# A change to a kernel

A Trainium2 kernel in Tile for eight cores. Each change is traced through the code before it is run; then its result is given, and at the end why.

## The inputs

From the reference program:

~~~python
kernel_name = 'mk_conv_attn_hybrid_d2_conv_nhwc256_r2_672dbb'
~~~

The reference program's inputs, by name, type and shape, before any split over the cores:

~~~text
x: bfloat16 [4, 32, 32, 128]
L0_conv_v_w: bfloat16 [128, 256]
L0_conv_v_b: bfloat16 [256]
L0_conv_qd_w: bfloat16 [128, 144]
L0_conv_qd_b: bfloat16 [144]
L0_conv_qs_w: bfloat16 [128, 72]
L0_conv_qw_w: bfloat16 [128, 72]
L0_conv_qw_b: bfloat16 [72]
L0_conv_out_w: bfloat16 [256, 128]
L0_conv_out_b: bfloat16 [128]
L0_conv_prior: bfloat16 [1, 1, 1, 1, 9, 2]
L0_conv_dscale: bfloat16 [1, 1, 1, 8, 1, 1]
L1_attn_W_x: bfloat16 [256, 128]
L1_attn_b_x: bfloat16 [256]
L1_attn_W_slice: bfloat16 [32, 32]
L1_attn_b_slice: bfloat16 [32]
L1_attn_W_temp: bfloat16 [1, 32]
L1_attn_b_temp: bfloat16 [1]
L1_attn_W_out: bfloat16 [128, 256]
L1_attn_b_out: bfloat16 [128]
L1_ffn_Wr: bfloat16 [128, 8]
L1_ffn_br: bfloat16 [8]
L1_ffn_ln_g: bfloat16 [8, 128]
L1_ffn_ln_b: bfloat16 [8, 128]
L1_ffn_W1: bfloat16 [8, 128, 512]
L1_ffn_b1: bfloat16 [8, 512]
L1_ffn_W2: bfloat16 [8, 512, 128]
L1_ffn_b2: bfloat16 [8, 128]
~~~

## The kernel

This version passes the check below. Parts that the changes do not touch are left out, as marked.

~~~python
import numpy as np
import ml_dtypes
import concourse.bass as bass
from concourse import mybir
F32 = mybir.dt.float32
BF = mybir.dt.bfloat16
F16 = mybir.dt.float16
U16 = mybir.dt.uint16
U32 = mybir.dt.uint32
A = mybir.AluOpType
AF = mybir.ActivationFunctionType
AX = mybir.AxisListType
TBL = 1 + 34 * 17
FRONT = 640
MAGIC = 12582912.0
LNL = float(np.log(-np.log(np.float32(1e-6))))
def input_shard_spec():
    return {"x": (("core_a", "core_b"), None, None, None)}
def _consts():
    ident = np.eye(128, dtype=np.float32)
    block = np.kron(np.eye(4), np.ones((32, 32))).astype(np.float32)
    gm = np.kron(np.eye(32), np.full((4, 4), 0.25)).astype(np.float32)
# ... lines 23 to 51 left out
class _Ordered:
    on = False
    def __init__(self, tc, eng):
        self._tc, self._eng, self._own = tc, eng, False
    def __getattr__(self, name):
        f = getattr(self._eng, name)
        if not (_Ordered.on or self._own) or name in ("partition_id", "snap"):
            return f
        def call(*a, **k):
            return self._tc.keep_in_program_order(f(*a, **k))
        return call
def kernel(tc, ins, outs):
    nc = tc.nc
    _Ordered.on = False
    V, S, T, Q = (_Ordered(tc, e) for e in (nc.vector, nc.scalar, nc.tensor, nc.sync))
    P = nc.gpsimd
# ... lines 68 to 75 left out
    with (
        tc.sbuf_pool(name="sb", bufs=1) as sb,
        tc.sbuf_pool(name="p2", bufs=1) as p2,
        tc.sbuf_pool(name="rot", bufs=2) as rot,
        tc.tile_pool(name="dr", bufs=1, space=bass.MemoryType.DRAM) as dr,
    ):
        p1_open = tc.sbuf_pool(name="p1", bufs=1)
        p1 = p1_open.__enter__()
# ... lines 84 to 86 left out
        K = tc.keep_in_program_order
        def bank(shape, dtype=F32):
            cnt[0] += 1
            return psp.tile(shape, dtype, name=f"pb{cnt[0]}", tag="pb")
# ... lines 91 to 96 left out
        xf = p1.tile([128, 8, 128], BF, name="xf")
        xo = sb.tile([128, 4, 128], BF, name="xo")
        cb = sb.tile([128, 400], BF, name="cb")
        c32 = sb.tile([128, 256], F32, name="c32")
        c16 = sb.tile([72, 72], F16, name="c16")
        tbl = p1.tile([72, 2, 512], F32, name="tbl")
        qdw = p1.tile([128, 144], BF, name="qdw")
        qsw = p1.tile([128, 72], BF, name="qsw")
        qww = p1.tile([128, 72], BF, name="qww")
        vw = p1.tile([128, 256], BF, name="vw")
        prs = p1.tile([9, 2], BF, name="prs")
        dsc = p1.tile([8, 1], BF, name="dsc")
        qb = p1.tile([72, 3], BF, name="qb")
        ows = sb.tile([128, 4, 128], BF, name="ows")
        vbr = p1.tile([8, 32], BF, name="vbr")
        w1 = p2.tile([128, 8, 512], BF, name="w1")
        w2 = sb.tile([128, 8, 4, 128], BF, name="w2")
# ... lines 114 to 121 left out
        P.dma_start(out=prs[:], in_=ins["L0_conv_prior"].rearrange("a b c d k t -> (a b c d k) t"))
        P.dma_start(out=dsc[:], in_=ins["L0_conv_dscale"].rearrange("a b c g d e -> (a b c g) (d e)"))
        P.dma_start(out=qb[:, 0:2], in_=ins["L0_conv_qd_b"].rearrange("(a b) -> a b", b=2))
        P.dma_start(out=qb[:, 2:3], in_=ins["L0_conv_qw_b"].rearrange("(a b) -> a b", b=1))
# ... lines 126 to 129 left out
        P.dma_start(out=vbr[:], in_=ins["L0_conv_v_b"].rearrange("(g c) -> g c", c=32))
        spr = p2.tile([128, 9, 128], BF, name="spr")
# ... lines 132 to 135 left out
        wxn = p2.tile([128, 2, 128], BF, name="wxn")
        nc.sync.dma_start(out=wxn[:], in_=ins["L1_attn_W_x"].rearrange("(a p) c -> p a c", p=128))
        won = p2.tile([128, 256], BF, name="won")
        nc.sync.dma_start(out=won[:], in_=ins["L1_attn_W_out"][:, :])
        wsn = p2.tile([32, 4, 32], BF, name="wsn")
# ... lines 141 to 143 left out
        bvr = p2.tile([4, 128], BF, name="bvr")
# ... lines 145 to 153 left out
        btB = p2.tile([128, 1], BF, name="btB")
        nc.sync.dma_start(out=btB[:], in_=ins["L1_attn_b_temp"][:].partition_broadcast(128))
        obr = sb.tile([1, 2, 128], BF, name="obr")
        nc.sync.dma_start(out=obr[:, 0], in_=ins["L0_conv_out_b"].rearrange("(o c) -> o c", o=1))
        nc.sync.dma_start(out=obr[:, 1], in_=ins["L1_attn_b_out"].rearrange("(o c) -> o c", o=1))
        bxB = p2.tile([128, 256], BF, name="bxB")
        nc.sync.dma_start(out=bxB[:], in_=ins["L1_attn_b_x"][:].partition_broadcast(128))
        wr = p2.tile([128, 8], BF, name="wr")
        nc.sync.dma_start(out=wr[:], in_=ins["L1_ffn_Wr"][:, :])
        brB = sb.tile([128, 8], BF, name="brB")
        nc.sync.dma_start(out=brB[:], in_=ins["L1_ffn_br"][:].partition_broadcast(128))
        fv = p2.tile([8, 2, 128], BF, name="fv")
        nc.sync.dma_start(out=fv[:, 0], in_=ins["L1_ffn_ln_g"][:, :])
        nc.sync.dma_start(out=fv[:, 1], in_=ins["L1_ffn_ln_b"][:, :])
        b1r = p2.tile([1, 8, 512], BF, name="b1r")
        nc.sync.dma_start(out=b1r[:], in_=ins["L1_ffn_b1"][:, :].unsqueeze(0))
        dh = p2.tile([128, 256], BF, name="dh")
        nc.sync.dma_start(out=dh[:], in_=dh_d[:, :])
        b2n = sb.tile([8, 128], BF, name="b2n")
        nc.sync.dma_start(out=b2n[:], in_=ins["L1_ffn_b2"][:, :])
        bxr = sb.tile([1, 256], BF, name="bxr")
        nc.sync.dma_start(out=bxr[:], in_=ins["L1_attn_b_x"].rearrange("(o c) -> o c", o=1))
        one = sb.tile([1, 128], BF, name="one")
        P.memset(one[:], 1.0)
        cns = sb.tile([128, 2], F32, name="cns")
        P.memset(cns[:, 0:1], 0.8)
        P.memset(cns[:, 1:2], 0.9)
        xe = p2.tile([128, 4, 128], F32, name="xe")
        xeb = p2.tile([128, 4, 128], BF, name="xeb")
        P.memset(xe[:, :, 127:128], 1.0)
# ... lines 184 to 189 left out
        mh = sb.tile([128, 4], F32, name="mh")
        P.memset(mh[:], -0.5)
        def rsqrt(out, var, eps):
            n = out.shape[-1]
            V.tensor_scalar(out=out, in0=var, scalar1=eps, scalar2=None, op0=A.add)
            P.tensor_tensor(out=out, in0=out, in1=mh[:, 0:n], op=A.pow)
        xT = bank([128, 1024], BF)
# ... lines 197 to 201 left out
        st = sb.tile([128, 2, 6], F32, name="st")
        for i in range(2):
            V.bn_stats(out=st[:, i], in_=xT[:, i * 512 : i * 512 + 512])
        mv = sb.tile([128, 2], F32, name="mv")
        V.bn_aggr(out=mv[:], in_=st[:])
        m2 = sb.tile([128, 2], F32, name="m2")
        V.tensor_copy(out=m2[:, 0:1], in_=mv[:, 0:1])
# ... lines 209 to 213 left out
        gs = sb.tile([128, 4], F32, name="gs")
        V.tensor_copy(out=gs[:, 0:2], in_=gp[:])
# ... lines 216 to 218 left out
        V.tensor_scalar(out=gs[:, 3:4], in0=gs[:, 2:3], scalar1=-1.0, scalar2=0.0, op0=A.mult, op1=A.max)
        rstd = sb.tile([128, 1], F32, name="rstd")
        rsqrt(rstd[:], gs[:, 3:4], 1e-5)
        nmr = sb.tile([128, 1], F32, name="nmr")
# ... lines 223 to 225 left out
        xno = p1.tile([128, 512], BF, name="xno")
        V.tensor_scalar(out=xno[:], in0=xoT[:], scalar1=rstd[:], scalar2=nmr[:], op0=A.mult, op1=A.add)
        xn = p1.tile([128, 1024], BF, name="xn")
        S.activation(out=xn[:], in_=xT[:], func=AF.Identity, scale=rstd[:], bias=nmr[:])
# ... lines 230 to 233 left out
        pvf = sb.tile([72, 4], F32, name="pvf")
        V.tensor_tensor(out=pvf[:, 0:2], in0=pvp[:, 0:2], in1=qb[:, 0:2], op=A.add)
        V.tensor_copy(out=pvf[:, 2:3], in_=pvp[:, 2:3])
        V.tensor_copy(out=pvf[:, 3:4], in_=qb[:, 2:3])
# ... lines 238 to 244 left out
        ft = lambda nm, dt=F32: p1.tile([72, 2, 256], dt, name=nm)
        sig, wgt = ft("sig"), ft("wgt", BF)
        for th in range(2):
# ... lines 248 to 250 left out
        for th in range(2):
# ... lines 252 to 260 left out
        vb = sb.tile([128, 4], F32, name="vb")
# ... lines 262 to 266 left out
        vt = sb.tile([128, FRONT + 4 * TBL, 2], BF, name="vt")
# ... lines 268 to 289 left out
        idt = p1.tile([72, 2, 16, 4, 16], F16, name="idt")
        wc = p1.tile([72, 2, 2, 256, 2], BF, name="wc")
        wdr = dr.tile([2, 8, 2, 9, 512], BF, name="wdr")
        w36 = p2.tile([128, 2, 512], BF, name="w36")
        P.memset(w36[:].rearrange("p a b -> p (a b)").bitcast(F32), 0.0)
        idx = sb.tile([128, 2, 4, 9, 16], U16, name="idx")
        w16 = lambda ap: ap.rearrange("p (h l) -> p h l", l=16)
        def prepare_a(th):
            h = lambda t_: t_[:, th]
            for pq, i, u, m in ((p_y, 1, uy, 6.0), (p_x, 0, ux, 3.0)):
                c = slice(th * 256, th * 256 + 256)
                V.scalar_tensor_tensor(
                    out=h(u), in0=pq[:, c], scalar=pvf[:, i : i + 1], in1=h(sig), op0=A.add, op1=A.mult
                )
                V.scalar_tensor_tensor(out=h(u), in0=h(u), scalar=m, in1=tbl[:, i, c], op0=A.mult, op1=A.add)
            V.tensor_scalar(out=h(uy), in0=h(uy), scalar1=0.0, scalar2=33.0, op0=A.max, op1=A.min)
            V.tensor_scalar(out=h(ux), in0=h(ux), scalar1=0.5, scalar2=17.0, op0=A.max, op1=A.min)
            V.tensor_scalar(out=h(fl), in0=h(uy), scalar1=-0.5, scalar2=MAGIC, op0=A.add, op1=A.add)
            V.tensor_scalar(out=h(ex), in0=h(ux), scalar1=MAGIC, scalar2=-MAGIC, op0=A.add, op1=A.add)
            V.tensor_scalar(out=h(ey), in0=h(fl), scalar1=-MAGIC, scalar2=0.0, op0=A.add, op1=A.max)
            V.tensor_tensor(out=h(dx), in0=h(ux), in1=h(ex), op=A.subtract)
            S.activation(out=h(ax), in_=h(dx), func=AF.Abs, scale=2.0)
        def send_weights(th):
            for cx in range(2):
                Q.dma_start(
                    out=w36[cx * 18 : cx * 18 + 18, th],
                    in_=wc[th * 54 : th * 54 + 18, th, cx].rearrange("p a b -> p (a b)"),
                )
            for cx in range(2):
                Q.dma_start(
                    out=wdr[th, :, cx].rearrange("g k n -> g k n"),
                    in_=wc[:, th, cx].rearrange("p a b -> p (a b)"),
                )
        def prepare_b(th):
            h = lambda t_: t_[:, th]
            V.tensor_scalar(out=h(ty), in0=h(ey), scalar1=17.0, scalar2=None, op0=A.mult)
            V.tensor_scalar(out=h(ty1), in0=h(ey), scalar1=17.0, scalar2=-1.0, op0=A.mult, op1=A.add)
            V.tensor_tensor(out=idt[:, th, :, 0], in0=w16(h(ex)), in1=w16(h(ty)), op=A.add)
            V.scalar_tensor_tensor(out=h(ox), in0=h(dx), scalar=0.0, in1=h(ex), op0=A.is_gt, op1=A.add)
            S.copy(out=idt[:, th, :, 1], in_=idt[:, th, :, 0])
            V.tensor_tensor(out=h(fy), in0=h(uy), in1=h(ey), op=A.subtract)
            V.tensor_tensor(out=idt[:, th, :, 2], in0=w16(h(ox)), in1=w16(h(ty1)), op=A.add)
            S.copy(out=idt[:, th, :, 3], in_=idt[:, th, :, 2])
            V.tensor_tensor(out=h(wj1), in0=h(fy), in1=h(wgt), op=A.mult)
            V.tensor_tensor(out=h(wj0), in0=h(wgt), in1=h(wj1), op=A.subtract)
            wjs = (wj0, wj1)
            for jj in (1, 0):
                V.tensor_tensor(out=wc[:, th, 1, :, jj], in0=h(ax), in1=h(wjs[jj]), op=A.mult)
            for jj in (1, 0):
                V.tensor_tensor(out=wc[:, th, 0, :, jj], in0=h(wjs[jj]), in1=wc[:, th, 1, :, jj], op=A.subtract)
            if th == 0:
                send_weights(0)
        def prepare_c(th):
            for h0 in (0, 8):
                ib = bank([128, 8, 4, 2, 9], F16)
                for q in range(8):
                    for gs in range(2):
                        T.transpose(
                            ib[gs * 64 : gs * 64 + 64, q].rearrange("p a b c -> p (a b c)"),
                            idt[:, th, h0 + q].rearrange("p a b -> p (a b)"),
                            c16[:],
                        )
                for gs in range(2):
                    pr = slice(gs * 64, gs * 64 + 64)
                    o_ = idx[pr, th, :, :, h0 : h0 + 8]
                    i_ = ib[pr, :, :, gs, :].rearrange("p h s k -> p s k h")
                    if gs or th:
                        S.copy(out=o_, in_=i_)
                    else:
                        V.tensor_copy(out=o_, in_=i_)
        wreps = {}
        def spread(th, s_):
            wreps[th, s_] = wrep = rot.tile([128, 9, 512], BF, name="wrep", bufs=5)
            if s_ == th * 3:
                return
            src = wdr[th, 2 * s_ : 2 * s_ + 2].rearrange("g c k n -> (g c) k n")
            for c in range(3):
                k3 = slice(c * 3, c * 3 + 3)
                Q.dma_start(out=wrep[:, k3], in_=src[:, k3].unsqueeze(1).to_broadcast([4, 32, 3, 512]))
        def spread_pe(th, k):
            wb = bank([128, 512])
            T.matmul(wb[:], lhsT=spr[:, k], rhs=w36[:, th], start=True, stop=True)
            S.copy(out=wreps[th, th * 3][:, k], in_=wb[:])
        prepare_a(0)
        prepare_b(0)
        prepare_c(0)
        for o_ in (Q, S, T, V):
            o_._own = True
        for s_ in range(3):
            spread(0, s_)
        wtl = p2.tile([128, 2, 32], BF, name="wtl")
        wsp = bank([128, 36], BF)
        T.transpose(wsp[:, 0:32], wsn[:].rearrange("p a b -> p (a b)"), idb[0:32, 0:32])
        T.transpose(wsp[:, 32:36], bvr[:], idb[0:4, 0:4])
        wtp = bank([128, 4, 128], BF)
        for hf in range(2):
            T.transpose(wtp[:, hf], wxn[:, hf], idb)
            T.transpose(wtp[:, 2 + hf], won[:, hf * 128 : hf * 128 + 128], idb)
        fvp = bank([128, 2, 8], BF)
        for i in range(2):
            T.transpose(fvp[:, i], fv[:, i], idb[0:8, 0:8])
        prepare_a(1)
        wtT = p2.tile([128, 4, 128], BF, name="wtT")
        fvT = p2.tile([128, 2, 8], F32, name="fvT")
        bv = p2.tile([128, 4], BF, name="bv")
        V.tensor_copy(out=bv[:], in_=wsp[:, 32:36])
        wsT = p2.tile([128, 32], BF, name="wsT")
        V.tensor_copy(out=wsT[:], in_=wsp[:, 0:32])
        V.tensor_copy(out=fvT[:], in_=fvp[:])
        bvf = p2.tile([128, 4], F32, name="bvf")
        V.tensor_copy(out=bvf[:, 0:3], in_=bv[:, 1:4])
        V.tensor_copy(out=bvf[:, 3:4], in_=btB[:])
        S.copy(out=wtT[:], in_=wtp[:])
        for k in range(9):
            spread_pe(0, k)
        bd = p2.tile([128, 2, 4, 32], BF, name="bd")
        V.tensor_tensor(
            out=bd[:, 0], in0=wsT[:].unsqueeze(1).to_broadcast([128, 4, 32]),
            in1=bm.rearrange("p (a b) -> p a b", b=32), op=A.mult,
        )
        V.tensor_scalar(
            out=bd[:, 1].rearrange("p a b -> p (a b)"), in0=bm, scalar1=bvf[:, 2:3], scalar2=None, op0=A.mult
        )
        prepare_b(1)
        send_weights(1)
        spread(0, 3)
        spread(1, 3)
        wcp = bank([128, 2, 2, 128])
        for hf in range(2):
            for i in range(2):
                T.matmul(
                    wcp[:, hf, i], lhsT=wxn[:, hf], rhs=bd[:, i].rearrange("p a b -> p (a b)"),
                    start=True, stop=True,
                )
        blp = bank([128, 2, 2])
        for i in range(2):
            T.matmul(blp[:, i], lhsT=bd[:, i].rearrange("p a b -> p (a b)"), rhs=bv[:, 0:2], start=True, stop=True)
        prepare_c(1)
        wcs = p2.tile([128, 2, 2, 128], BF, name="wcs")
        S.copy(out=wcs[:], in_=wcp[:])
        bl = p2.tile([128, 2, 2], F32, name="bl")
        blx = p2.tile([128, 4, 2], F32, name="blx")
        def biases():
            V.tensor_scalar(out=bl[:, 0], in0=blp[:, 0], scalar1=bvf[:, 1:2], scalar2=-LNL, op0=A.add, op1=A.add)
            V.tensor_scalar(out=bl[:, 1], in0=blp[:, 1], scalar1=bvf[:, 3:4], scalar2=None, op0=A.add)
            for i, (m, a) in enumerate(((-1.0, -0.4), (-1.0, 0.4), (1.0, 0.5), (1.0, 0.4))):
                V.tensor_scalar(out=blx[:, i], in0=bl[:, 1], scalar1=m, scalar2=a, op0=A.mult, op1=A.add)
        ids = p2.tile([128, 8], BF, name="ids")
        P.memset(ids[:], 0.0)
        scr = p2.tile([128, 8], BF, name="scr")
        V.tensor_copy(out=scr[:, 0:1], in_=ids[:, bass.ds(oth, 1)])
        _Ordered.on = True
        p1_open.__exit__(None, None, None)
        late_open = tc.sbuf_pool(name="late", bufs=1, reuse_waits="tile")
        sb = late_open.__enter__()
        tt = sb.tile([128, 4, 128], F32, name="tt")
        lnT = sb.tile([128, 2, 256], BF, name="lnT")
        eT = sb.tile([128, 2, 2, 256], BF, name="eT")
        nmx = sb.tile([128, 2, 2], F32, name="nmx")
        sums = sb.tile([128, 2, 2], F32, name="sums")
        m20 = sb.tile([128, 2, 128], F32, name="m20")
        f0 = sb.tile([128, 2], F32, name="f0")
        zx0 = sb.tile([128, 2], F32, name="zx0")
        own = sb.tile([128, 2, 2, 2], F32, name="own")
        msg = sb.tile([128, 264], U16, name="msg")
        vtu = vt[:].rearrange("p a b -> p (a b)").bitcast(U32)
        def stats(src, nm, ts):
            s6 = sb.tile([128, 4, 6], F32, name="s6" + nm)
            ag = sb.tile([128, 4, 2], F32, name="ag" + nm)
            for t in ts:
                V.bn_stats(out=s6[:, t], in_=src[:, t])
            for t in ts:
                V.bn_aggr(out=ag[:, t], in_=s6[:, t])
            return ag
        gats, accs = {}, {}
        def gather(th, s_):
            gats[th, s_] = G = rot.tile([128, 2304], U32, name="G", bufs=4)
            base = FRONT + s_ * TBL
            ix = idx[:, th, s_].rearrange("p a b -> p (a b)")
            for c in range(3):
                P.indirect_copy(
                    G[:, c * 768 : c * 768 + 768], vtu[:, base : base + TBL], ix[:, c * 48 : c * 48 + 48], True
                )
        def weigh(th, s_, c):
            if s_ == 0 and c == 0:
                accs[th] = acc = psp.tile([128, 2, 128], F32, name=f"acc{th}", tag="acc", bufs=2)
                for t in range(2):
                    T.matmul(
                        acc[:, t], lhsT=one[:], rhs=obr[:, 0], start=(t == 0), stop=False, skip_group_check=True
                    )
                for t in range(2):
                    T.matmul(
                        acc[:, t], lhsT=idb, rhs=xo[:, th * 2 + t], start=False, stop=False, skip_group_check=True
                    )
            gb = gats[th, s_][:].bitcast(BF)
            wf = wreps[th, s_][:].rearrange("p a b -> p (a b)")
            cs = slice(c * 1536, c * 1536 + 1536)
            (P if (th, s_, c) == (1, 3, 2) else V).tensor_tensor(out=gb[:, cs], in0=gb[:, cs], in1=wf[:, cs], op=A.mult)
            gj = gb.rearrange("p (n j) -> p n j", j=2)
            for k in range(c * 3, c * 3 + 3):
                for t in range(2):
                    c0 = k * 256 + t * 128
                    for jj in range(2):
                        T.matmul(
                            accs[th][:, t], lhsT=gj[:, c0 : c0 + 128, jj], rhs=ows[:, s_],
                            start=False, stop=(s_ == 3 and k == 8 and jj == 1), skip_group_check=True,
                        )
        def attend(th):
# ... lines 498 to 501 left out
            r1 = sb.tile([128, 2], F32, name="r1" + nm_)
            V.tensor_scalar(out=r1[:], in0=ag[:, 0:2, 1], scalar1=1e-5, scalar2=None, op0=A.add)
            S.activation(out=r1[:], in_=r1[:], func=AF.Ln)
            S.activation(out=r1[:], in_=r1[:], func=AF.Exp, scale=-0.5)
            h2 = slice(th * 2, th * 2 + 2)
            S.copy(out=tt[:, h2], in_=acc[:])
            yield "norm"
            ln = sb.tile([128, 2, 128], BF, name="ln" + nm_)
            for t in range(2):
# ... lines 511 to 513 left out
                )
            yield "ln"
            lnp = bank([128, 256], BF)
            for t in range(2):
                T.transpose(lnp[:, t * 128 : t * 128 + 128], ln[:, t], idb)
            copy(lnT[:, th], lnp[:])
            yield "lnT"
            tm = [bank([128, 256]) for _ in range(2)]
            lg = [bank([128, 256]) for _ in range(2)]
            for hf in range(2):
                T.matmul(tm[hf][:], lhsT=wcs[:, hf, 1], rhs=lnT[:, th], start=True, stop=True)
            for hf in range(2):
                T.matmul(lg[hf][:], lhsT=wcs[:, hf, 0], rhs=lnT[:, th], start=True, stop=True)
            xpp = bank([128, 2, 256])
            for t in range(2):
                T.matmul(xpp[:, t], lhsT=lnT[:, th, t * 128 : t * 128 + 128], rhs=wxT, start=True, stop=(th == 1))
                if th == 0:
                    T.matmul(xpp[:, t], lhsT=one[:], rhs=bxr[:], start=False, stop=True)
            yield "proj"
            tp = sb.tile([128, 2, 256], F32, name="tp" + nm_)
            lb = sb.tile([128, 2, 256], F32, name="lb" + nm_)
            for hf in range(2):
                h1 = slice(hf, hf + 1)
                if th:
                    V.tensor_scalar(
                        out=tp[:, hf], in0=tm[hf][:], scalar1=blx[:, 0, h1], scalar2=blx[:, 1, h1],
                        op0=A.max, op1=A.min,
                    )
                else:
                    S.activation(out=tp[:, hf], in_=tm[hf][:], func=AF.Relu, bias=blx[:, 3, h1])
                S.activation(out=lb[:, hf], in_=lg[hf][:], func=AF.Identity, bias=bl[:, 0, h1])
            yield "temp"
            for hf in range(2):
                if th:
                    S.activation(out=tp[:, hf], in_=tp[:, hf], func=AF.Ln, bias=blx[:, 2, hf : hf + 1])
                else:
                    S.activation(out=tp[:, hf], in_=tp[:, hf], func=AF.Relu, scale=-1.0, bias=cns[:, 0:1])
                    S.activation(out=tp[:, hf], in_=tp[:, hf], func=AF.Ln, scale=-1.0, bias=cns[:, 1:2])
                S.activation(out=tp[:, hf], in_=tp[:, hf], func=AF.Exp, scale=-1.0)
            xp = sb.tile([128, 2, 256], BF, name="xp" + nm_)
            if th == 0:
                S.copy(out=xp[:], in_=xpp[:])
            else:
                V.tensor_tensor(
                    out=xp[:], in0=xpp[:], in1=bxB[:].unsqueeze(1).to_broadcast([128, 2, 256]), op=A.add
                )
            yield "inv"
            z = sb.tile([128, 2, 256], F32, name="z" + nm_)
            zx = zx0 if th == 0 else sb.tile([128, 2], F32, name="zx1")
            for hf in range(2):
                h1 = slice(hf, hf + 1)
                V.tensor_tensor_reduce(
                    out=z[:, hf], in0=lb[:, hf], in1=tp[:, hf], scale=1.0, op0=A.mult, op1=A.max,
                    scalar=-3.0e38 if th == 0 else zx0[:, h1], accum_out=zx[:, h1],
                )
                V.tensor_scalar(out=nmx[:, th, h1], in0=zx[:, h1], scalar1=-1.0, scalar2=None, op0=A.mult)
                S.activation(
                    out=eT[:, th, hf], in_=z[:, hf], func=AF.Exp, bias=nmx[:, th, h1],
                    accum_out=sums[:, th, h1],
                )
            if th == 1:
                df = sb.tile([128, 2], F32, name="df")
                V.tensor_tensor(out=df[:], in0=nmx[:, 1], in1=nmx[:, 0], op=A.subtract)
                S.activation(out=f0[:], in_=df[:], func=AF.Exp)
            yield "exp"
            en = sb.tile([128, 2, 2, 128], BF, name="en" + nm_)
            for hf in range(2):
                enp = bank([128, 2, 128], BF)
                for t in range(2):
                    T.transpose(enp[:, t], eT[:, th, hf, t * 128 : t * 128 + 128], idb)
                copy(en[:, hf], enp[:])
            yield "en"
            ebd = sb.tile([128, 2, 128], BF, name="ebd" + nm_)
            m2p, etps = [], []
            for hf in range(2):
                c = slice(hf * 128, hf * 128 + 128)
                etp = bank([128, 128])
                for t in range(2):
                    T.matmul(etp[:], lhsT=xp[:, t, c], rhs=en[:, hf, t], start=(t == 0), stop=(t == 1))
                etps.append(etp)
                if th:
                    V.tensor_tensor(out=ebd[:, hf], in0=etp[:], in1=bm, op=A.mult)
            if th == 0:
                yield "et"
                for hf in range(2):
                    V.tensor_tensor(out=ebd[:, hf], in0=etps[hf][:], in1=bm, op=A.mult)
                yield "ebd"
            for hf in range(2):
                m2p.append(bank([128, 128]))
                T.matmul(m2p[hf][:], lhsT=ebd[:, hf], rhs=wtT[:, 2 + hf], start=True, stop=True)
                if th == 0:
                    S.copy(out=m20[:, hf], in_=m2p[hf][:])
            if th == 0:
                return
            V.tensor_tensor(out=sums[:, 0], in0=sums[:, 0], in1=f0[:], op=A.mult)
            V.tensor_copy(out=own[:, 0, 0], in_=nmx[:, 1])
            V.tensor_tensor(out=own[:, 0, 1], in0=sums[:, 0], in1=sums[:, 1], op=A.add)
            for hf in range(2):
                V.scalar_tensor_tensor(
                    out=msg[:, hf * 128 : hf * 128 + 128].bitcast(BF), in0=m20[:, hf],
                    scalar=f0[:, hf : hf + 1], in1=m2p[hf][:], op0=A.mult, op1=A.add,
                )
            V.tensor_copy(
                out=msg[:, 256:264].bitcast(F32), in_=own[:, 0].rearrange("p a b -> p (a b)")
            )
        for s_ in range(4):
            gather(0, s_)
        for c in range(3):
            weigh(0, 0, c)
            if c == 0:
                biases()
        ae = p2.tile([128, 8, 128], BF, name="ae")
        w1s = p2.tile([128, 8, 4, 128], BF, name="w1s")
        for e in range(8):
            S.activation(out=ae[:, e], in_=dh[:, 0:128], func=AF.Copy, scale=fvT[:, 0, e : e + 1])
        S.copy(out=ae[:, :, 127], in_=fvT[:, 1])
        wps = {}
        def first_pe(e):
            wps[e] = wp = bank([128, 512])
            T.matmul(wp[:], lhsT=ae[:, e], rhs=w1[:, e], start=True, stop=False)
            T.matmul(wp[:], lhsT=dh[0:1, 128:256], rhs=b1r[:, e], start=False, stop=True)
        def first_out(e):
            S.copy(out=w1s[:, e], in_=wps[e][:].rearrange("p (h k) -> p k h", k=4))
        def first(e):
            first_pe(e)
            first_out(e)
        S.preload_act_table_set("natural_log_exp_and_others")
        for i in range(9):
            weigh(0, 1 + i // 3, i % 3)
            if i >= 4:
                for k in range(2 * i - 8, min(2 * i - 6, 9)):
                    spread_pe(1, k)
        for s_ in range(3):
            spread(1, s_)
        wxT = wtT[:, 0:2].rearrange("p a b -> p (a b)")
        for s_ in range(4):
            gather(1, s_)
        a0 = attend(0)
        for i in range(12):
            weigh(1, i // 3, i % 3)
            if 3 <= i < 6:
                next(a0)
            if i == 6:
                for _ in range(3):
                    next(a0)
        Q.dma_start(out=w2[:], in_=ins["L1_ffn_W2"].rearrange("e (p k) d -> p e k d", k=4))
        a1 = attend(1)
        for w, to in (
            (a0, "exp"), (a1, "norm"), (a0, "en"), (a1, "ln"), (a1, "lnT"), (a0, "et"), (a1, "proj"),
            (a0, "ebd"), (a1, "temp"), (a1, "inv"), (a0, None), (a1, "exp"), (a1, "en"), (a1, None),
        ):
            assert next(w, None) == to
            if w is a1 and to == "norm":
                first(0)
# ... lines 668 to 674 left out
        hi = sb.tile([128, 2, 4, 128], BF, name="hi")
        for h2 in (slice(0, 2), slice(2, 4)):
            P.tensor_copy(out=hi[:, 0, h2], in_=tt[:, h2])
            P.tensor_tensor(out=hi[:, 1, h2], in0=tt[:, h2], in1=hi[:, 0, h2], op=A.subtract)
        every = sb.tile([128, 8, 264], U16, name="every")
        with tc.collective(replica_groups=groups, shared_outs=[every[:]], sems=1) as cc:
            (recv,) = cc.sems
            cc.remote_dma_broadcast_einops(every[:], msg[:], remote_sem=recv, repeat="R p f -> S p R f")
            wrp = bank([128, 8])
            T.matmul(wrp[:], lhsT=dh[:, 0:128], rhs=wr[:], start=True, stop=True)
            wrf = p2.tile([128, 8], F32, name="wrf")
            S.copy(out=wrf[:], in_=wrp[:])
# ... lines 687 to 699 left out
        peer = sb.tile([128, 256], U16, name="peer")
        slot = every[:, bass.ds(oth, 1), 0:256].rearrange("p o f -> p (o f)")
        pv = every[:].bitcast(F32)[:, bass.ds(oth, 1), 128:132].rearrange("p o f -> p (o f)")
        mm = sb.tile([128, 2], F32, name="mm")
        ff = sb.tile([128, 2, 2], F32, name="ff")
        V.tensor_tensor(out=mm[:], in0=own[:, 0, 0], in1=pv[:, 0:2], op=A.min)
        V.tensor_tensor(out=ff[:, 0], in0=mm[:], in1=own[:, 0, 0], op=A.subtract)
        V.tensor_tensor(out=ff[:, 1], in0=mm[:], in1=pv[:, 0:2], op=A.subtract)
        S.activation(out=ff[:], in_=ff[:], func=AF.Exp)
        V.tensor_copy(out=peer[:], in_=slot)
        ss = sb.tile([128, 2, 2], F32, name="ss")
        V.tensor_tensor(out=ss[:, 1], in0=pv[:, 2:4], in1=ff[:, 1], op=A.mult)
        V.tensor_tensor(out=ss[:, 0], in0=own[:, 0, 1], in1=ff[:, 0], op=A.mult)
        fo = sb.tile([128, 2, 2], F32, name="fo")
        sm = sb.tile([128, 2], F32, name="sm")
        V.tensor_tensor(out=sm[:], in0=ss[:, 0], in1=ss[:, 1], op=A.add)
        V.tensor_tensor(out=fo[:], in0=ff[:], in1=ff[:, 0:1].to_broadcast([128, 2, 2]), op=A.mult)
        cf = sb.tile([128, 2], F32, name="cf")
# ... lines 718 to 720 left out
        V.reciprocal(out=cf[:], in_=cf[:])
        V.tensor_tensor(out=fo[:], in0=fo[:], in1=cf[:].unsqueeze(1).to_broadcast([128, 2, 2]), op=A.mult)
        r2 = sb.tile([128, 2, 2, 128], BF, name="r2")
        ra = sb.tile([128, 2, 128], F32, name="ra")
        S.activation(out=ra[:, 1], in_=peer[:, 128:256].bitcast(BF), func=AF.Identity, scale=fo[:, 1, 1:2])
# ... lines 726 to 728 left out
        for hf in range(2):
# ... lines 730 to 735 left out
        t2 = sb.tile([128, 4, 128], F32, name="t2")
        qv = sb.tile([128, 2, 4], F32, name="qv")
        q2 = sb.tile([128, 4], F32, name="q2")
        s6 = sb.tile([128, 4, 6], F32, name="s6b")
        bg = sb.tile([128, 4, 2], F32, name="agb")
        for th in (1, 0):
# ... lines 742 to 748 left out
            h2 = slice(th * 2, th * 2 + 2)
            S.copy(out=t2[:, h2], in_=ap_[:])
            for t in range(th * 2, th * 2 + 2):
                V.bn_stats(out=s6[:, t], in_=ap_[:, t - th * 2])
            for t in range(th * 2, th * 2 + 2):
                V.bn_aggr(out=bg[:, t], in_=s6[:, t])
            V.tensor_scalar(
                out=qv[:, 1, h2], in0=bg[:, h2, 1], scalar1=1.0 + 1e-5, scalar2=1e-10, op0=A.mult, op1=A.add
            )
            S.activation(out=q2[:, h2], in_=qv[:, 1, h2], func=AF.Ln)
            S.activation(out=q2[:, h2], in_=q2[:, h2], func=AF.Exp, scale=-0.5)
            if th == 0:
                for e in range(5, 8):
# ... lines 762 to 770 left out
        xeT = sb.tile([128, 512], BF, name="xeT")
        for th in (1, 0):
            xbp = bank([128, 256], BF)
            for t in range(2):
                T.transpose(xbp[:, t * 128 : t * 128 + 128], xeb[:, th * 2 + t], idb)
            V.tensor_copy(out=xeT[:, th * 256 : th * 256 + 256], in_=xbp[:])
        _Ordered.on = False
        for t in range(4):
            P.tensor_scalar(
                out=xe[:, t, 0:127], in0=t2[:, t, 0:127], scalar1=bg[:, t, 0:1], scalar2=q2[:, t : t + 1],
                op0=A.subtract, op1=A.mult,
            )
        P.tensor_scalar(out=qv[:, 0], in0=bg[:, :, 1], scalar1=1e-5, scalar2=None, op0=A.add)
        P.tensor_tensor(out=qv[:, 0], in0=qv[:, 0], in1=mh[:], op=A.pow)
        iq2 = sb.tile([128, 4], F32, name="iq2")
        P.tensor_tensor(out=iq2[:], in0=qv[:, 1], in1=q2[:], op=A.mult)
        P.tensor_tensor(out=iq2[:], in0=iq2[:], in1=qv[:, 0], op=A.mult)
        ps_open.__exit__(None, None, None)
        psf_open = tc.psum_pool(name="psf", bufs=2, reuse_waits="tile")
        psf = psf_open.__enter__()
        hTs = {}
        def up(e):
            hT = rot.tile([128, 4, 512], BF, name="hT", bufs=4)
            hTs[e] = hT
            for k in range(2):
                hp = psf.tile([128, 2, 512], F32, name="hp")
                for i in range(2):
                    T.matmul(hp[:, i], lhsT=w1s[:, e, 2 * k + i], rhs=xeT[:], start=True, stop=True)
                S.activation(out=hT[:, 2 * k : 2 * k + 2], in_=hp[:], func=AF.Gelu)
        acc_in = [t2]
        def down(e):
            hT = hTs[e]
            yp = psf.tile([128, 4, 128], F32, name="yp")
            for k in range(4):
                for t in range(4):
                    T.matmul(
                        yp[:, t], lhsT=hT[:, k, t * 128 : t * 128 + 128], rhs=w2[:, e, k],
                        start=(k == 0 and t == 0), stop=(k == 3), skip_group_check=True,
                    )
            o = fin if e == 7 else res
            for t in range(4):
                V.scalar_tensor_tensor(
                    out=o[:, t], in0=yp[:, t], scalar=gw[:, t, e : e + 1],
                    in1=acc_in[0][:, t], op0=A.mult, op1=A.add,
                )
            acc_in[0] = o
        fin = sb.tile([128, 4, 128], BF, name="fin")
        res = sb.tile([128, 4, 128], F32, name="res")
        up(0)
        xep = psf.tile([128, 512], F32, name="xep", tag="m")
        for t in range(4):
            T.transpose(xep[:, t * 128 : t * 128 + 128], xe[:, t], idf)
        xef = sb.tile([128, 512], F32, name="xef")
        V.tensor_copy(out=xef[:], in_=xep[:])
        rp = psf.tile([128, 4, 8], F32, name="rp", tag="m")
        for t in range(4):
            T.matmul(rp[:, t], lhsT=xef[:, t * 128 : t * 128 + 128], rhs=wrf[:], start=True, stop=True)
        rl = sb.tile([128, 4, 8], F32, name="rl")
        mx = sb.tile([128, 4, 8], F32, name="mx")
        V.tensor_tensor(out=rl[:], in0=rp[:], in1=iq2[:].unsqueeze(2).to_broadcast([128, 4, 8]), op=A.mult)
        V.tensor_tensor(out=rl[:], in0=rl[:], in1=brB[:].unsqueeze(1).to_broadcast([128, 4, 8]), op=A.add)
        for t in range(4):
            V.max(out=mx[:, t], in_=rl[:, t])
        ms = sb.tile([128, 4], F32, name="ms")
        V.tensor_tensor(out=ms[:], in0=mx[:, :, 0], in1=mx[:, :, 1], op=A.add)
        re = sb.tile([128, 4, 8], F32, name="re")
        for t in range(4):
            V.tensor_scalar(
                out=re[:, t], in0=rl[:, t], scalar1=2.0, scalar2=ms[:, t : t + 1], op0=A.mult, op1=A.subtract
            )
        rk = sb.tile([128, 4, 8], F32, name="rk")
        V.tensor_tensor(out=rk[:], in0=rl[:], in1=mx[:, :, 1:2].to_broadcast([128, 4, 8]), op=A.is_ge)
        up(1)
        up(2)
        K(S.activation(out=re[:], in_=re[:], func=AF.Tanh, scale=0.5))
        V.tensor_scalar(out=re[:], in0=re[:], scalar1=0.5, scalar2=0.5, op0=A.mult, op1=A.add)
        gw = sb.tile([128, 4, 8], F32, name="gw")
        V.tensor_tensor(out=gw[:], in0=re[:], in1=rk[:], op=A.mult)
        gwb = sb.tile([128, 4, 8], BF, name="gwb")
        V.tensor_copy(out=gwb[:], in_=gw[:])
        down(0)
        for e in range(3, 8):
            up(e)
            down(e - 2)
            if e == 3:
                gtp = psf.tile([8, 4, 128], BF, name="gtp", tag="m")
                for t in range(4):
                    T.transpose(gtp[:, t], gwb[:, t], idb)
                gwT = sb.tile([8, 4, 128], BF, name="gwT")
                V.tensor_copy(out=gwT[:], in_=gtp[:])
            if e == 4:
                b2p = psf.tile([128, 4, 128], F32, name="b2p", tag="m")
                for t in range(4):
                    T.matmul(b2p[:, t], lhsT=gwT[:, t], rhs=b2n[:], start=True, stop=True)
                V.tensor_tensor(out=res[:], in0=b2p[:], in1=res[:], op=A.add)
        down(6)
        down(7)
        allo = rot.tile([128, 8, 512], BF, name="allo", tag="G", bufs=4)
        with tc.collective(replica_groups=groups, shared_outs=[allo[:]], sems=1) as cc:
            (recv,) = cc.sems
            cc.remote_dma_broadcast_einops(
# ... lines 872 to 876 left out
        nc.scalar.dma_start(out=od[:, 4:8], in_=allo[:, 4:8])
        late_open.__exit__(None, None, None)
        psf_open.__exit__(None, None, None)
~~~

## The check

Each version is built for the chip and then run in the instruction-level simulator with its race detector on. The run must end, and the outputs must be finite and agree with the reference within bounds. A version can fail by a data race, a semaphore race, a deadlock, NaN or inf, wrong values, a read of memory that it has not written, or a refusal by the build. The simulator fills memory that was never written with NaN and refuses most reads of bytes that still belong to an earlier tile. Tile gives a tile its slot at its first write; tiles of one tag take their slots in the order in which the code first writes them, while other ready work may be reordered; a deadlock over slots is found when the kernel is built.

## Change 1, to the kernel above

~~~diff
--- before.py
+++ after.py
@@ -175,9 +175,6 @@
         nc.sync.dma_start(out=bxr[:], in_=ins["L1_attn_b_x"].rearrange("(o c) -> o c", o=1))
         one = sb.tile([1, 128], BF, name="one")
         P.memset(one[:], 1.0)
-        cns = sb.tile([128, 2], F32, name="cns")
-        P.memset(cns[:, 0:1], 0.8)
-        P.memset(cns[:, 1:2], 0.9)
         xe = p2.tile([128, 4, 128], F32, name="xe")
         xeb = p2.tile([128, 4, 128], BF, name="xeb")
         P.memset(xe[:, :, 127:128], 1.0)
@@ -330,15 +327,15 @@
             V.tensor_tensor(out=h(fy), in0=h(uy), in1=h(ey), op=A.subtract)
             V.tensor_tensor(out=idt[:, th, :, 2], in0=w16(h(ox)), in1=w16(h(ty1)), op=A.add)
             S.copy(out=idt[:, th, :, 3], in_=idt[:, th, :, 2])
+            yield
             V.tensor_tensor(out=h(wj1), in0=h(fy), in1=h(wgt), op=A.mult)
             V.tensor_tensor(out=h(wj0), in0=h(wgt), in1=h(wj1), op=A.subtract)
             wjs = (wj0, wj1)
             for jj in (1, 0):
                 V.tensor_tensor(out=wc[:, th, 1, :, jj], in0=h(ax), in1=h(wjs[jj]), op=A.mult)
+            yield
             for jj in (1, 0):
                 V.tensor_tensor(out=wc[:, th, 0, :, jj], in0=h(wjs[jj]), in1=wc[:, th, 1, :, jj], op=A.subtract)
-            if th == 0:
-                send_weights(0)
         def prepare_c(th):
             for h0 in (0, 8):
                 ib = bank([128, 8, 4, 2, 9], F16)
@@ -371,7 +368,9 @@
             T.matmul(wb[:], lhsT=spr[:, k], rhs=w36[:, th], start=True, stop=True)
             S.copy(out=wreps[th, th * 3][:, k], in_=wb[:])
         prepare_a(0)
-        prepare_b(0)
+        for _ in prepare_b(0):
+            pass
+        send_weights(0)
         prepare_c(0)
         for o_ in (Q, S, T, V):
             o_._own = True
@@ -399,7 +398,6 @@
         bvf = p2.tile([128, 4], F32, name="bvf")
         V.tensor_copy(out=bvf[:, 0:3], in_=bv[:, 1:4])
         V.tensor_copy(out=bvf[:, 3:4], in_=btB[:])
-        S.copy(out=wtT[:], in_=wtp[:])
         for k in range(9):
             spread_pe(0, k)
         bd = p2.tile([128, 2, 4, 32], BF, name="bd")
@@ -410,8 +408,8 @@
         V.tensor_scalar(
             out=bd[:, 1].rearrange("p a b -> p (a b)"), in0=bm, scalar1=bvf[:, 2:3], scalar2=None, op0=A.mult
         )
-        prepare_b(1)
-        send_weights(1)
+        b1_ = prepare_b(1)
+        next(b1_)
         spread(0, 3)
         spread(1, 3)
         wcp = bank([128, 2, 2, 128])
@@ -424,15 +422,15 @@
         blp = bank([128, 2, 2])
         for i in range(2):
             T.matmul(blp[:, i], lhsT=bd[:, i].rearrange("p a b -> p (a b)"), rhs=bv[:, 0:2], start=True, stop=True)
-        prepare_c(1)
         wcs = p2.tile([128, 2, 2, 128], BF, name="wcs")
         S.copy(out=wcs[:], in_=wcp[:])
+        S.copy(out=wtT[:], in_=wtp[:])
         bl = p2.tile([128, 2, 2], F32, name="bl")
-        blx = p2.tile([128, 4, 2], F32, name="blx")
+        blx = p2.tile([128, 3, 2], F32, name="blx")
         def biases():
             V.tensor_scalar(out=bl[:, 0], in0=blp[:, 0], scalar1=bvf[:, 1:2], scalar2=-LNL, op0=A.add, op1=A.add)
             V.tensor_scalar(out=bl[:, 1], in0=blp[:, 1], scalar1=bvf[:, 3:4], scalar2=None, op0=A.add)
-            for i, (m, a) in enumerate(((-1.0, -0.4), (-1.0, 0.4), (1.0, 0.5), (1.0, 0.4))):
+            for i, (m, a) in enumerate(((-1.0, -0.4), (-1.0, 0.4), (1.0, 0.5))):
                 V.tensor_scalar(out=blx[:, i], in0=bl[:, 1], scalar1=m, scalar2=a, op0=A.mult, op1=A.add)
         ids = p2.tile([128, 8], BF, name="ids")
         P.memset(ids[:], 0.0)
@@ -526,37 +524,27 @@
                 T.matmul(lg[hf][:], lhsT=wcs[:, hf, 0], rhs=lnT[:, th], start=True, stop=True)
             xpp = bank([128, 2, 256])
             for t in range(2):
-                T.matmul(xpp[:, t], lhsT=lnT[:, th, t * 128 : t * 128 + 128], rhs=wxT, start=True, stop=(th == 1))
-                if th == 0:
-                    T.matmul(xpp[:, t], lhsT=one[:], rhs=bxr[:], start=False, stop=True)
+                T.matmul(xpp[:, t], lhsT=lnT[:, th, t * 128 : t * 128 + 128], rhs=wxT, start=True, stop=True)
             yield "proj"
             tp = sb.tile([128, 2, 256], F32, name="tp" + nm_)
             lb = sb.tile([128, 2, 256], F32, name="lb" + nm_)
             for hf in range(2):
                 h1 = slice(hf, hf + 1)
-                if th:
-                    V.tensor_scalar(
-                        out=tp[:, hf], in0=tm[hf][:], scalar1=blx[:, 0, h1], scalar2=blx[:, 1, h1],
-                        op0=A.max, op1=A.min,
-                    )
-                else:
-                    S.activation(out=tp[:, hf], in_=tm[hf][:], func=AF.Relu, bias=blx[:, 3, h1])
+                V.tensor_scalar(
+                    out=tp[:, hf], in0=tm[hf][:], scalar1=blx[:, 0, h1], scalar2=blx[:, 1, h1],
+                    op0=A.max, op1=A.min,
+                )
                 S.activation(out=lb[:, hf], in_=lg[hf][:], func=AF.Identity, bias=bl[:, 0, h1])
             yield "temp"
             for hf in range(2):
-                if th:
-                    S.activation(out=tp[:, hf], in_=tp[:, hf], func=AF.Ln, bias=blx[:, 2, hf : hf + 1])
-                else:
-                    S.activation(out=tp[:, hf], in_=tp[:, hf], func=AF.Relu, scale=-1.0, bias=cns[:, 0:1])
-                    S.activation(out=tp[:, hf], in_=tp[:, hf], func=AF.Ln, scale=-1.0, bias=cns[:, 1:2])
+                S.activation(out=tp[:, hf], in_=tp[:, hf], func=AF.Ln, bias=blx[:, 2, hf : hf + 1])
                 S.activation(out=tp[:, hf], in_=tp[:, hf], func=AF.Exp, scale=-1.0)
             xp = sb.tile([128, 2, 256], BF, name="xp" + nm_)
-            if th == 0:
-                S.copy(out=xp[:], in_=xpp[:])
-            else:
-                V.tensor_tensor(
-                    out=xp[:], in0=xpp[:], in1=bxB[:].unsqueeze(1).to_broadcast([128, 2, 256]), op=A.add
-                )
+            bias_x = lambda: V.tensor_tensor(
+                out=xp[:], in0=xpp[:], in1=bxB[:].unsqueeze(1).to_broadcast([128, 2, 256]), op=A.add
+            )
+            if th:
+                bias_x()
             yield "inv"
             z = sb.tile([128, 2, 256], F32, name="z" + nm_)
             zx = zx0 if th == 0 else sb.tile([128, 2], F32, name="zx1")
@@ -575,6 +563,8 @@
                 df = sb.tile([128, 2], F32, name="df")
                 V.tensor_tensor(out=df[:], in0=nmx[:, 1], in1=nmx[:, 0], op=A.subtract)
                 S.activation(out=f0[:], in_=df[:], func=AF.Exp)
+            if th == 0:
+                bias_x()
             yield "exp"
             en = sb.tile([128, 2, 2, 128], BF, name="en" + nm_)
             for hf in range(2):
@@ -620,8 +610,11 @@
             gather(0, s_)
         for c in range(3):
             weigh(0, 0, c)
-            if c == 0:
-                biases()
+            next(b1_, None)
+            if c == 1:
+                send_weights(1)
+                prepare_c(1)
+        biases()
         ae = p2.tile([128, 8, 128], BF, name="ae")
         w1s = p2.tile([128, 8, 4, 128], BF, name="w1s")
         for e in range(8):
@@ -654,8 +647,10 @@
             if 3 <= i < 6:
                 next(a0)
             if i == 6:
-                for _ in range(3):
-                    next(a0)
+                next(a0)
+            if i == 9:
+                next(a0)
+                next(a0)
         Q.dma_start(out=w2[:], in_=ins["L1_ffn_W2"].rearrange("e (p k) d -> p e k d", k=4))
         a1 = attend(1)
         for w, to in (
@@ -774,7 +769,6 @@
             for t in range(2):
                 T.transpose(xbp[:, t * 128 : t * 128 + 128], xeb[:, th * 2 + t], idb)
             V.tensor_copy(out=xeT[:, th * 256 : th * 256 + 256], in_=xbp[:])
-        _Ordered.on = False
         for t in range(4):
             P.tensor_scalar(
                 out=xe[:, t, 0:127], in0=t2[:, t, 0:127], scalar1=bg[:, t, 0:1], scalar2=q2[:, t : t + 1],
@@ -789,24 +783,28 @@
         psf_open = tc.psum_pool(name="psf", bufs=2, reuse_waits="tile")
         psf = psf_open.__enter__()
         hTs = {}
-        def up(e):
-            hT = rot.tile([128, 4, 512], BF, name="hT", bufs=4)
-            hTs[e] = hT
-            for k in range(2):
+        def up(e, ks=(0, 1)):
+            if 0 in ks:
+                hTs[e] = rot.tile([128, 4, 512], BF, name="hT", bufs=4)
+            hT = hTs[e]
+            for k in ks:
                 hp = psf.tile([128, 2, 512], F32, name="hp")
                 for i in range(2):
                     T.matmul(hp[:, i], lhsT=w1s[:, e, 2 * k + i], rhs=xeT[:], start=True, stop=True)
                 S.activation(out=hT[:, 2 * k : 2 * k + 2], in_=hp[:], func=AF.Gelu)
         acc_in = [t2]
+        yps = {}
         def down(e):
             hT = hTs[e]
-            yp = psf.tile([128, 4, 128], F32, name="yp")
+            yps[e] = yp = psf.tile([128, 4, 128], F32, name="yp")
             for k in range(4):
                 for t in range(4):
                     T.matmul(
                         yp[:, t], lhsT=hT[:, k, t * 128 : t * 128 + 128], rhs=w2[:, e, k],
                         start=(k == 0 and t == 0), stop=(k == 3), skip_group_check=True,
                     )
+        def gate(e):
+            yp = yps[e]
             o = fin if e == 7 else res
             for t in range(4):
                 V.scalar_tensor_tensor(
@@ -822,9 +820,12 @@
             T.transpose(xep[:, t * 128 : t * 128 + 128], xe[:, t], idf)
         xef = sb.tile([128, 512], F32, name="xef")
         V.tensor_copy(out=xef[:], in_=xep[:])
+        up(1, (0,))
         rp = psf.tile([128, 4, 8], F32, name="rp", tag="m")
         for t in range(4):
             T.matmul(rp[:, t], lhsT=xef[:, t * 128 : t * 128 + 128], rhs=wrf[:], start=True, stop=True)
+        up(1, (1,))
+        down(0)
         rl = sb.tile([128, 4, 8], F32, name="rl")
         mx = sb.tile([128, 4, 8], F32, name="mx")
         V.tensor_tensor(out=rl[:], in0=rp[:], in1=iq2[:].unsqueeze(2).to_broadcast([128, 4, 8]), op=A.mult)
@@ -840,31 +841,36 @@
             )
         rk = sb.tile([128, 4, 8], F32, name="rk")
         V.tensor_tensor(out=rk[:], in0=rl[:], in1=mx[:, :, 1:2].to_broadcast([128, 4, 8]), op=A.is_ge)
-        up(1)
+        S.activation(out=re[:], in_=re[:], func=AF.Tanh, scale=0.5)
         up(2)
-        K(S.activation(out=re[:], in_=re[:], func=AF.Tanh, scale=0.5))
         V.tensor_scalar(out=re[:], in0=re[:], scalar1=0.5, scalar2=0.5, op0=A.mult, op1=A.add)
         gw = sb.tile([128, 4, 8], F32, name="gw")
         V.tensor_tensor(out=gw[:], in0=re[:], in1=rk[:], op=A.mult)
         gwb = sb.tile([128, 4, 8], BF, name="gwb")
         V.tensor_copy(out=gwb[:], in_=gw[:])
-        down(0)
+        gate(0)
+        down(1)
+        gate(1)
         for e in range(3, 8):
             up(e)
-            down(e - 2)
             if e == 3:
                 gtp = psf.tile([8, 4, 128], BF, name="gtp", tag="m")
                 for t in range(4):
                     T.transpose(gtp[:, t], gwb[:, t], idb)
                 gwT = sb.tile([8, 4, 128], BF, name="gwT")
                 V.tensor_copy(out=gwT[:], in_=gtp[:])
+            down(e - 1)
             if e == 4:
                 b2p = psf.tile([128, 4, 128], F32, name="b2p", tag="m")
                 for t in range(4):
                     T.matmul(b2p[:, t], lhsT=gwT[:, t], rhs=b2n[:], start=True, stop=True)
                 V.tensor_tensor(out=res[:], in0=b2p[:], in1=res[:], op=A.add)
-        down(6)
+            gate(e - 1)
         down(7)
+        gate(7)
+        _Ordered.on = False
+        for o_ in (Q, S, T, V):
+            o_._own = False
         allo = rot.tile([128, 8, 512], BF, name="allo", tag="G", bufs=4)
         with tc.collective(replica_groups=groups, shared_outs=[allo[:]], sems=1) as cc:
             (recv,) = cc.sems
~~~

### Trace

1. Hunks in order.
 a. `cns` ([128, 2] F32 in `sb`) and its memsets go.
 b. `prepare_b` becomes a generator with two yields and no longer calls `send_weights(0)`.
 c. `prepare_b(0)` is drained in a loop, then `send_weights(0)` runs.
 d. `S.copy(out=wtT[:], in_=wtp[:])` moves behind nine `spread_pe` calls, `wcp` and `blp`; tag `pb`.
 e. `prepare_b(1)` stops at its first yield. Its rest, `send_weights(1)` and `prepare_c(1)` move into the `weigh(0, 0, c)` loop; `wc`, `idt`, `wj0`, `wj1`, `wdr`, `w36`, `idx`.
 f. `blx` shrinks from four rows to three; `biases()` follows the loop.
 g. `attend`: the `th == 0` branches go, and `bias_x` reads `xpp` later.
 h. The `next(a0)` calls shift to i = 6 and i = 9.
 i. `_Ordered.on = False` moves to the end, with a reset of `_own`.
 j. `up` takes `ks`, `down` is split into `down` and `gate`, and the tail is reordered; tags `hT`, `hp`, `yp`, `m`.

2. Removed names. `cns` was read only in the old `th == 0` arms, which are gone. `blx[:, 3]` had one reader, the removed Relu. The indices left are 0, 1 and 2, inside [128, 3, 2]. `bxr` is still loaded but no printed line reads it, which harms nothing.

3. New arithmetic for `th == 0`. `tp` is clamped by V from PSUM `tm`, then Ln with bias `blx[:, 2]`, then Exp. That is the path `th == 1` already took. Old chain: with u = t + b, relu(u + 0.4), relu(0.8 − ·), then Ln(0.9 − ·) gives u clamped to [−0.4, 0.4] plus 0.5. New chain: t clamped to [−b − 0.4, −b + 0.4], plus b + 0.5. The values agree. `bias_x` adds `bxB`, the same vector as the removed `one` × `bxr` matmul, and V takes one PSUM input, as the Trainium skill requires.

4. Does `xp` get written before its reader? For th = 0, `bias_x()` runs before `yield "exp"`; the first reader is `lhsT=xp[:, t, c]`, after `yield "en"`. `xpp` stays in its bank longer, but weigh trips 7 to 11 take no `bank()`, and `(a0, "exp")` comes first in the list. Closed.

5. Schedule of a0. i = 3, 4, 5 give norm, ln, lnT; i = 6 gives proj; i = 9 gives temp and inv. The list then asserts "exp" from a0, which is the next yield. The asserts hold.

6. The moved `wtT` copy. Order on tag `pb`: `wsp`, `wtp`, `fvp`, nine `wb`, `wcp`, `blp`, then the S copies of `wcp` and `wtp`. Could a `wb` need the slot of `wtp` while S must finish that `wb` first? With strict rotation over about six slots it would be a cycle, since S is in program order. With slots taken from a free pool at first write, `wtp` merely occupies one, and the others turn over because each `wb` is freed by its own S copy. The slot count is in left-out lines. Free-pool allocation makes this unlikely to stick, so the item remains a minor risk.

7. Tail, tag by tag.
 - `hp`: two slots. `up(0)` fills both, and `up(1, (0,))` waits on a Gelu already ahead on S.
 - `yp`: `down(0)` and `down(1)` take both. `down(2)` needs `gate(0)`, which V reaches after `gwb`; that needs Tanh, which stands on S behind the Gelus of `up(0)` and `up(1)` only. No T instruction needed by those stands behind `down(2)`.
 - `m`: `xep`, `rp`, `gtp`, `b2p`; `gtp` needs the `xef` copy, `b2p` needs the first `rl`.
 - `hT`: four slots; `up(4)` needs `down(0)`, long issued.
 The gates run 0, 1, then 2 to 6 for e = 3 to 7, then 7: eight in all, with `fin` at 7. `res` is written by `gate(0)` before the `b2p` add. No cycle.

8. Hunk i. `_own` was True for all four wrappers since `prepare_c(0)`, so the old `on = False` changed nothing for them. Order is unchanged until the reset before `allo`.

9. Generator trips. `next(b1_)` runs through `S.copy(out=idt[:, th, :, 3] ...)`. Trip c = 0 writes `wj1`, `wj0`, `wc[:, 1, 1]`. Trip c = 1 writes `wc[:, 1, 0]` and exhausts it, then `send_weights(1)` and `prepare_c(1)` run. Trip c = 2 gets None. `w36` th = 1 is filled before `spread_pe(1, k)` at i = 4, `wdr[1]` before `spread(1, s_)`, and `idx[:, 1]` before `gather(1, s_)`. Data order is right.

10. Lifetime of those tiles is a separate question. `idt = p1.tile(...)`, `wc = p1.tile(...)` and `ft` with `p1.tile` (`wgt` for one) live in pool `p1`. The line `p1_open.__exit__(None, None, None)` stands after the `scr` copy and the diff does not move it. The weigh loop comes after that line. So `op=A.mult` into `wj1` from `wgt`, the `wc` writes, the DMAs of `send_weights(1)` and the transposes of `idt` in `prepare_c(1)` all touch tiles of a closed pool. Before the change every printed use of a `p1` tile preceded the exit.

11. Is the space really reassigned? `late_open = tc.sbuf_pool(name="late", ...)` opens directly after, and its tiles may take the bytes of `p1`. The first late write comes in `attend(0)` at i = 3, after all `p1` accesses in program order. The old bytes would therefore probably still be intact when read, if the accesses were let through and later tiles waited for them. That depends on whether releases collect accessors traced after the exit. No printed line closes it: nothing keeps `wc` or `idt` alive past the exit, and tiles needed later, such as `w36` and `spr`, were put in `p2`.

12. Weighing. The arithmetic, yields, tail slots and operand rules hold. The one certain irregularity is on every schedule: write and read accesses to `p1` tiles after `p1` is closed. It is met first when the kernel is traced, before any simulation, so a refusal at build is the likeliest result. An ordering fault against `late` tiles or a read of disowned bytes comes behind, then the `wtp` slot. A pass stays possible if releases wait for every accessor, late ones included.

Verdict before the run: the build refuses it (chance of passing: 30 in 100).

### Result

The version deadlocked.

~~~text
concourse.bass_interp.DeadlockException: Deadlock detected!
Tile G_798 (needed by I-799, InstIndirectCopy from kernel.py::468) is waiting for a slot of tag 'G' (without tag= or offset=, a tile's tag is its name) of pool 'rot' (bufs=4); all of that tag's slots are held by G_517, G_521, G_790, G_794.
If the tiles on a line above must be live at the same time, raise bufs= for their tag or give some of them another tag.
Core 0, ins I-495, BassTilePoolBoundary (release boundary of pool p1) from kernel.py::440 deadlocked waiting for instruction I-562, InstDMACopy from kernel.py::61 to complete in instruction I-495
Core 0, ins I-495, BassTilePoolBoundary (release boundary of pool p1) from kernel.py::440 deadlocked waiting for instruction I-563, InstDMACopy from kernel.py::61 to complete in instruction I-495
Core 0, ins I-495, BassTilePoolBoundary (release boundary of pool p1) from kernel.py::440 deadlocked waiting for instruction I-1643, BassTileRelease from test.py::541 to start in instruction I-495
Core 0, ins I-496, BassTilePoolBoundary (alloc boundary of pool late) from kernel.py::442 deadlocked waiting for instruction I-495, BassTilePoolBoundary (release boundary of pool p1) from kernel.py::440 to start in instruction I-496
Core 0, ins I-562, InstDMACopy from kernel.py::61 deadlocked waiting for instruction I-496, BassTilePoolBoundary (alloc boundary of pool late) from kernel.py::442 to start in instruction I-562
Core 0, ins I-563, InstDMACopy from kernel.py::61 deadlocked waiting for instruction I-562, InstDMACopy from kernel.py::61 to start in instruction I-563
Core 0, ins I-564, InstDMACopy from kernel.py::61 deadlocked waiting for instructio
~~~

## Trying a fix

Steps 10 and 11. I-495, the `p1` release boundary, awaits I-562 and I-563, DMA copies (likely `send_weights(1)`), while I-562 awaits I-496, the `late` alloc boundary, which awaits I-495. `G_798` is likely downstream. The message is cut. Repair: run the loop before the exit, keeping the staggering.

~~~diff
--- before.py
+++ after.py
@@ -438,26 +438,5 @@
         V.tensor_copy(out=scr[:, 0:1], in_=ids[:, bass.ds(oth, 1)])
         _Ordered.on = True
-        p1_open.__exit__(None, None, None)
-        late_open = tc.sbuf_pool(name="late", bufs=1, reuse_waits="tile")
-        sb = late_open.__enter__()
-        tt = sb.tile([128, 4, 128], F32, name="tt")
-        lnT = sb.tile([128, 2, 256], BF, name="lnT")
-        eT = sb.tile([128, 2, 2, 256], BF, name="eT")
-        nmx = sb.tile([128, 2, 2], F32, name="nmx")
-        sums = sb.tile([128, 2, 2], F32, name="sums")
-        m20 = sb.tile([128, 2, 128], F32, name="m20")
-        f0 = sb.tile([128, 2], F32, name="f0")
-        zx0 = sb.tile([128, 2], F32, name="zx0")
-        own = sb.tile([128, 2, 2, 2], F32, name="own")
-        msg = sb.tile([128, 264], U16, name="msg")
         vtu = vt[:].rearrange("p a b -> p (a b)").bitcast(U32)
-        def stats(src, nm, ts):
-            s6 = sb.tile([128, 4, 6], F32, name="s6" + nm)
-            ag = sb.tile([128, 4, 2], F32, name="ag" + nm)
-            for t in ts:
-                V.bn_stats(out=s6[:, t], in_=src[:, t])
-            for t in ts:
-                V.bn_aggr(out=ag[:, t], in_=s6[:, t])
-            return ag
         gats, accs = {}, {}
         def gather(th, s_):
@@ -493,4 +472,33 @@
                             start=False, stop=(s_ == 3 and k == 8 and jj == 1), skip_group_check=True,
                         )
+        for s_ in range(4):
+            gather(0, s_)
+        for c in range(3):
+            weigh(0, 0, c)
+            next(b1_, None)
+            if c == 1:
+                send_weights(1)
+                prepare_c(1)
+        p1_open.__exit__(None, None, None)
+        late_open = tc.sbuf_pool(name="late", bufs=1, reuse_waits="tile")
+        sb = late_open.__enter__()
+        tt = sb.tile([128, 4, 128], F32, name="tt")
+        lnT = sb.tile([128, 2, 256], BF, name="lnT")
+        eT = sb.tile([128, 2, 2, 256], BF, name="eT")
+        nmx = sb.tile([128, 2, 2], F32, name="nmx")
+        sums = sb.tile([128, 2, 2], F32, name="sums")
+        m20 = sb.tile([128, 2, 128], F32, name="m20")
+        f0 = sb.tile([128, 2], F32, name="f0")
+        zx0 = sb.tile([128, 2], F32, name="zx0")
+        own = sb.tile([128, 2, 2, 2], F32, name="own")
+        msg = sb.tile([128, 264], U16, name="msg")
+        def stats(src, nm, ts):
+            s6 = sb.tile([128, 4, 6], F32, name="s6" + nm)
+            ag = sb.tile([128, 4, 2], F32, name="ag" + nm)
+            for t in ts:
+                V.bn_stats(out=s6[:, t], in_=src[:, t])
+            for t in ts:
+                V.bn_aggr(out=ag[:, t], in_=s6[:, t])
+            return ag
         def attend(th):
             nm_ = str(th)
@@ -607,12 +615,4 @@
                 out=msg[:, 256:264].bitcast(F32), in_=own[:, 0].rearrange("p a b -> p (a b)")
             )
-        for s_ in range(4):
-            gather(0, s_)
-        for c in range(3):
-            weigh(0, 0, c)
-            next(b1_, None)
-            if c == 1:
-                send_weights(1)
-                prepare_c(1)
         biases()
         ae = p2.tile([128, 8, 128], BF, name="ae")
~~~

All printed `p1` accesses now precede its exit, so the release boundary has nothing behind it to await. `gather` and `weigh` use no `late` tile, and the order of compute instructions stays as the change set it. No tile is added or enlarged. What remains is the longer hold of `wtp` and `blp` on tag `pb`, whose slot count is left out, and a later fault that the deadlock hid. Chance of passing: 85 in 100.

The patched version passed the check.

The pass confirms that the order of the `p1` accesses and the exit was the fault, and that the longer holds of `wtp` and `blp` did no harm in this check; the patched version was not run on a chip. The patch cures the fault for the check. It adds no order between compute instructions and keeps the staggering; `late` now opens only after the first weigh loop. Which DMA copies I-562 and I-563 are stays a guess.

## Why change 1 failed

The deciding rule comes from the message: a pool's release boundary waits for every accessor of its tiles, those traced after the exit included, and a pool opened behind it on its bytes, as `late` here, starts only after that release. Work that touches a tile of the closed pool, yet is held behind the new pool's opening, closes a cycle. The message reports that I-562 waits for I-496.

Before the change, `prepare_b(1)`, `send_weights(1)` and `prepare_c(1)` all stood above `p1_open.__exit__(None, None, None)`, so every printed accessor of `p1` preceded the boundary.

On a chip. The build stops while the instructions are being ordered, so no program exists and nothing reaches a chip.

The trace in hindsight. The place was found in step 10: "all touch tiles of a closed pool". The class was wrong, in step 12: "a refusal at build is the likeliest result". That assumed a check at trace time against access to a closed pool, which nothing printed shows. Step 11 asked "whether releases collect accessors traced after the exit", and the closing sentence of step 12 took a yes as a way to pass. The yes gives the deadlock instead, since it makes the release wait for work that stands behind the opening of `late`. Step 11's "nothing keeps `wc` or `idt` alive past the exit" was also wrong, because the release boundary does wait for later accesses.

Step 6 left `wtp` as a minor risk; the patched version keeps that copy where the change put it and passes. Step 7's finding of no cycle in the tail agrees with that pass, since the patch leaves the tail alone.

To carry over. When work is moved later, compare its new place with the exit of every pool whose tiles it touches. In Tile an access traced after the exit, and after the opening of a pool behind that exit, can make the release wait for work that itself waits for the new pool.
